# A change to a kernel

A Trainium2 kernel in raw Bass. Each change is traced through the code before it is run; then its result is given, and at the end why.

## The inputs

From the reference program:

~~~python
kernel_name = 'mk_seq_postln_d2_jaxref_r8_f1b02a'
~~~

The reference program's inputs, by name, type and shape:

~~~text
L0_attn_x: float32 [4, 1024, 128]
L0_attn_mask: int32 [4, 256]
L0_attn_Wq: float32 [128, 128]
L0_attn_bq: float32 [128]
L0_attn_Wk: float32 [128, 128]
L0_attn_bk: float32 [128]
L0_attn_Wv: float32 [128, 128]
L0_attn_bv: float32 [128]
L0_attn_Wo: float32 [128, 128]
L0_attn_bo: float32 [128]
L0_ffn_Wq: float32 [128, 2560]
L0_ffn_Wkv: float32 [128, 5120]
L0_ffn_Ws: float32 [128, 40]
L0_ffn_Wd: float32 [128, 40]
L0_ffn_Wo: float32 [64, 640]
L1_attn_Wq: float32 [128, 128]
L1_attn_bq: float32 [128]
L1_attn_Wk: float32 [128, 128]
L1_attn_bk: float32 [128]
L1_attn_Wv: float32 [128, 128]
L1_attn_bv: float32 [128]
L1_attn_Wo: float32 [128, 128]
L1_attn_bo: float32 [128]
L1_ffn_w_r: float32 [128, 1]
L1_ffn_b_r: float32 [1]
L1_ffn_W1: float32 [128, 512]
L1_ffn_b1: float32 [512]
L1_ffn_W2: float32 [512, 128]
L1_ffn_b2: float32 [128]
~~~

## The kernel

This version passes the check below. Parts that the changes do not touch are left out, as marked.

~~~python
import concourse.bass as bass
from concourse import mybir
from contextlib import ExitStack, nullcontext
F32 = mybir.dt.float32
F32R = mybir.dt.float32r
BF16 = mybir.dt.bfloat16
I32 = mybir.dt.int32
ALU = mybir.AluOpType
ACT = mybir.ActivationFunctionType
AX = mybir.AxisListType
P = 128
B, T, D = 4, 1024, 128
# ... lines 13 to 19 left out
    def __init__(self, eng, sem, base=0):
        self.eng, self.sem, self.base, self.n = eng, sem, base, 0
# ... lines 22 to 52 left out
        st.link(nc.vector.scalar_tensor_tensor(rs[:, :], half_step, 1.5, rs[:, :], ALU.add, ALU.mult))
        yield
    for half in range(2):
        for t in range(4 * half, 4 * half + 4):
            st.done(nc.vector.tensor_scalar(out[:, t, :], y[:, t, :], mv[:, t, 0:1], rs[:, t:t + 1],
                                            ALU.subtract, ALU.mult))
        yield
def layer_norm(nc, st, y, out, stats, mv, rs, tmp):
    st.settle()
    for _ in layer_norm_parts(nc, st, y, out, stats, mv, rs, tmp):
        pass
LN_PARTS = 8
LN_STEPS = 3 * NT + 3 + 9
class Signals:
    def __init__(self, nc):
        self.nc, self.held, self.handles = nc, ExitStack(), []
    def names(self, tag):
        def sem(name):
            self.handles.append(self.held.enter_context(self.nc.semaphore(tag + name)))
            return self.handles[-1]
        return sem
    def clear(self, eng):
        numbers = sorted(handle.num for handle in self.handles)
        first = 0
        for n in range(1, len(numbers) + 1):
            if n == len(numbers) or numbers[n] != numbers[n - 1] + 1:
                eng.sem_clear(range(numbers[first], numbers[n - 1] + 1))
                first = n
    def release(self):
        self.held.close()
class Programs:
    def sync(self, body):
        self.sync_body = body
    def gpsimd(self, body):
        self.gpsimd_body = body
    def scalar(self, body):
        self.scalar_body = body
    def tensor(self, body):
        self.tensor_body = body
    def vector(self, body):
        self.vector_body = body
SAFE_LOW, SAFE_HIGH = 1e-18, 1e18
def only_if(eng, flag):
    return eng.If(eng.value_load(flag[0:1, 2:3], min_val=0, max_val=1))
def safe_parts(nc, dve, judged, recips, ok, good):
    nc.vector.tensor_scalar(ok, recips, SAFE_LOW, None, ALU.is_ge).then_inc(judged, 1)
    yield
    dve.wait_ge(judged, 1)
    nc.vector.scalar_tensor_tensor(ok, recips, SAFE_HIGH, ok, ALU.is_le, ALU.mult).then_inc(judged, 1)
    yield
    dve.wait_ge(judged, 2)
    nc.vector.reduce_sum(good[:, 0:1], ok, AX.X).then_inc(judged, 1)
def turn_counts(nc, pe, judged, good, ident, row):
    pe.wait_ge(judged, 3)
    nc.tensor.matmul(row, good[:, 0:1], ident[:, :], start=True, stop=True).then_inc(judged, 1)
def raise_flag(nc, dve, judged, row, total, count, flag):
    dve.wait_ge(judged, 4)
    nc.vector.reduce_sum(total[0:1, 0:1], row, AX.X).then_inc(judged, 1)
    dve.wait_ge(judged, 5)
    nc.vector.tensor_scalar(flag, total[0:1, 0:1], float(count), None, ALU.is_lt).then_inc(judged, 1)
    dve.wait_ge(judged, 6)
class ExpertFront:
    NH, E, DH, TOP = 8, 5, 64, 3
    NG = 2 * NH
    HALF_W = 3 * DH // 2 * E
    GATE_STEPS = 2 + 4 + 2 * (E - 1) + 4 + 1 + 4
    HALVES = ((0, HALF), (HALF, T))
    def __init__(self, nc, ctx, signals, I, tag):
        NH, E, NG = self.NH, self.E, self.NG
        self.nc, self.I, self.tag = nc, I, tag
        held = lambda name, shape: ctx.enter_context(nc.sbuf_tensor(tag + name, shape, F32))
        self.picked, self.xT = held("picked", [P, 2, NT, NH * E]), held("xT", [P, T])
        self.base = self.end = nc.sbuf_base
        sb, sem = self.place, signals.names(tag)
        self.w = sb("w", [P, 2, 2, 2, self.HALF_W], F32R)
        self.raw_w = sb("raw_w", [P, 2, self.HALF_W])
        self.wg = sb("wg", [P, NG * E])
        self.xh, self.xl = sb("xh", [P, 2, T], F32R), sb("xl", [P, 2, T], F32R)
        self.gate = sb("gate", [P, NT, NG * E])
        self.g15 = sb("g15", [P, 2, NT, NH, 3, E])
# ... lines 133 to 138 stand in the diff
        size = 2 if dt == BF16 else 4
        for n in shape[1:]:
            size *= n
        self.end += -(-size // 32) * 32
        return tensor.ap()
    def load_gates(self, sp):
        at = self.NH * self.E
        sp.dma_start(self.wg[:, 0:at], self.I["L0_ffn_Ws"]).then_inc(self.w_in, 16)
        sp.dma_start(self.wg[:, at:], self.I["L0_ffn_Wd"]).then_inc(self.w_in, 16)
    def load_weights(self, sp, n, h):
# ... lines 149 to 156 stand in the diff
        self.nc.gpsimd.tensor_tensor(self.w[:, par, 1, :, :], self.raw_w[:, :, :], self.w[:, par, 0, :, :].bitcast(F32), ALU.subtract).then_inc(self.w_low, 1)
    def zero_beats(self):
        self.nc.gpsimd.memset(self.beats[:, :, :, :], 0.0).then_inc(self.clear, 1)
    def exps(self, r, bank):
        return self.nc.scalar.activation(self.gate[:, 4 * r:4 * r + 4, :], bank[:, 0:4 * self.NG * self.E].rearrange("p (t c) -> p t c", t=4), ACT.Exp, scale=-1.0)
    def split_high(self, b):
        for lo, hi in self.HALVES:
            self.nc.scalar.copy(self.xh[:, b % 2, lo:hi], self.xT[:, lo:hi]).then_inc(self.x_high, 1)
    def split_low(self, dve, b):
        for r, (lo, hi) in enumerate(self.HALVES):
            dve.wait_ge(self.x_high, 2 * b + r + 1)
            self.nc.vector.tensor_tensor(self.xl[:, b % 2, lo:hi], self.xT[:, lo:hi], self.xh[:, b % 2, lo:hi].bitcast(F32), ALU.subtract).then_inc(self.x_low, 1)
    def gate_parts(self, dve, b, shares_done=None):
        nc, gate, beats, mask, picked = self.nc, self.gate, self.beats, self.mask, self.picked
        NH, E, NG, DH = self.NH, self.E, self.NG, self.DH
        st = Steps(dve, self.steps, self.GATE_STEPS * b)
        gb = gate[:, :, :]
        st.done(nc.vector.tensor_scalar(gb, gb, 1.0, None, ALU.add))
        yield
        st.settle_apart()
        for t in range(0, NT, 2):
            st.done(nc.vector.reciprocal(gb[:, t:t + 2, :], gb[:, t:t + 2, :]))
            yield
        st.settle()
        g = gb.rearrange("p t (g e) -> p (t g) e", e=E)
        for e in range(E):
            for lo, hi, op in ((0, e, ALU.is_ge), (e + 1, E, ALU.is_gt)):
                if lo < hi:
                    st.done(nc.vector.tensor_tensor(beats[:, :, e, lo:hi], g[:, :, lo:hi], g[:, :, e:e + 1].broadcast_to([P, NT * NG, hi - lo]), op))
                    yield
        st.settle()
        for c in range(0, NT * NG, NT * NG // 4):
            some = slice(c, c + NT * NG // 4)
            st.done(nc.vector.reduce_sum(mask[:, some, :], beats[:, some, :, :], AX.X))
            yield
        st.settle()
        st.done(nc.vector.tensor_scalar(mask[:, :, :], mask[:, :, :], float(self.TOP), None, ALU.is_lt))
        yield
        st.settle()
        m = mask[:, :, :].rearrange("p (t s g) e -> p t s (g e)", t=NT, s=2)
        if shares_done is not None:
            dve.wait_ge(*shares_done)
        st.done(nc.vector.tensor_copy(picked[:, b % 2, :, :], m[:, :, 1, :]))
        yield
        by_head = lambda a: a.rearrange("p t (h e) -> p t h e", e=E)
        gs, gd = by_head(gb[:, :, 0:NH * E]), by_head(gb[:, :, NH * E:])
        laid = self.g15[:, b % 2, :, :, :, :]
        for j in (1, 2):
            st.done(nc.vector.tensor_tensor(laid[:, :, :, j, :], gs, by_head(m[:, :, 0, :]), ALU.mult))
            yield
        st.done(nc.vector.scalar_tensor_tensor(laid[:, :, :, 0, :], gd, float(DH) ** -0.5, by_head(m[:, :, 1, :]), ALU.mult, ALU.mult))
        st.settle()
        assert st.n == self.GATE_STEPS, st.n
def linear_into(nc, x_dram, out, ps, ident, I, place, signals, front):
    ctx = ExitStack()
    with ctx:
        sb = lambda name, shape, dt=F32: ctx.enter_context(nc.sbuf_tensor("a_" + name, shape, dt))
        sem = signals.names("a_")
        NJ = HD + 1
        SPENT = 4 * (4 * T + (B - 1) * NT * D)
        sb("hole", [P, (front.end - front.base - SPENT) // 4])
        relu, expo = sb("relu", [P, 2, T]), sb("expo", [P, 2, T])
        xs = sb("xs", [P, B * NT, D])
        wq, wk, wo = (sb(n, [P, D]) for n in ("wq", "wk", "wo"))
        wv = sb("wv", [P, HD, D])
        bq, bk, bv = sb("bq", [P, 1]), sb("bk", [P, 1]), sb("bv", [P, HD])
        bo_all = sb("bo_all", [P, D])
        sel, heads, spread = sb("sel", [P, HD, P]), sb("heads", [P, H]), sb("spread", [H, D])
        xT = sb("xT", [P, 2, T])
        q, k = sb("q", [P, 2, T]), sb("k", [P, 2, T])
        kv, scan, qscan = sb("kv", [P, 3, T]), sb("scan", [P, 3, T]), sb("qscan", [P, 3, T])
        den, share = sb("den", [P, NT * H]), sb("share", [P, NT * H])
        share_rows = sb("share_rows", [H, T])
        rden, vals = sb("rden", [P, T]), sb("vals", [P, T])
        xb, y = sb("xb", [P, 2, NT, D]), sb("y", [P, NT, D])
        stats, mv, rs, shift = sb("stats", [P, NT, 6]), sb("mv", [P, NT, 2]), sb("rs", [P, NT]), sb("shift", [P, NT])
        tmp = sb("tmp", [P, 2, NT])
        x_in = [sem(f"x_in{b}") for b in range(B)]
        ident_in, qk_in, sel_in, v_in, o_in, ones_rdy = map(sem, ("ident_in", "qk_in", "sel_in", "v_in", "o_in", "ones"))
        filled, used_act, used_dve = map(sem, ("filled", "used_act", "used_dve"))
# ... lines 237 to 270 left out
        def _(sp):
# ... lines 272 to 288 left out
            front.load_gates(sp)
            for n in range(2):
                front.load_weights(sp, n, n)
        @block.gpsimd
        def _(pool):
# ... lines 294 to 313 left out
            def scaled_scan(b, j):
# ... lines 315 to 318 left out
                elif s >= 3:
                    pool.wait_ge(acc_ps, b * HD + (j - 3 if j > 3 else j - 2))
                nc.gpsimd.tensor_tensor(qscan[:, s % 3, :], scan[:, s % 3, :], q[:, b % 2, :], ALU.mult).then_inc(qs_rdy, 1)
            for b in range(B):
                for j in range(NJ):
# ... lines 324 to 328 left out
                    if j == 7 and b in (1, 2):
                        front.low_weights(pool, b - 1, b - 1)
                    if j == 4 and b == B - 1:
                        pool.wait_ge(q_rdy, 2 * B)
                        front.zero_beats()
        @block.scalar
        def _(act):
            nc.scalar.preload_act_table(ACT.Exp)
            def piece(n, kind, b, half):
# ... lines 338 to 343 left out
                elif kind in ("q", "k"):
# ... lines 345 to 352 left out
                elif kind == "turn_next":
                    nc.scalar.copy(front.xT[:, cols], bank).then_inc(used_act, 1)
                elif kind == "gates":
# ... lines 356 to 358 left out
                    front.exps(half, bank).then_inc(used_act, 1)
                elif kind == "turn_share":
                    nc.scalar.copy(share_rows[:, cols], bank[0:H, :]).then_inc(used_act, 1)
                elif kind == "spread":
# ... lines 363 to 371 left out
            for b in range(B):
                for j in range(NJ):
# ... lines 374 to 376 left out
                    if j == 6 and b in (1, 2):
                        front.high_weights(act, b - 1, b - 1)
                    if j == 4 and b == B - 1:
                        act.wait_ge(*reads(index["turn_next", b, 1]))
                        front.split_high(0)
# ... lines 382 to 384 left out
        def _(pe):
            def piece(n, kind, b, half):
# ... lines 387 to 394 left out
                elif kind in ("q", "k"):
# ... lines 396 to 399 left out
                elif kind == "turn_next":
# ... lines 401 to 404 left out
                elif kind == "gates":
                    pe.wait_ge(*reads(index["turn_next", b, half]))
                    if half == 0:
                        pe.wait_ge(front.w_in, 16 * 2)
                    for j in range(4):
                        t = 4 * half + j
                        last = nc.tensor.matmul(bank[:, j * front.NG * front.E:(j + 1) * front.NG * front.E], front.xT[:, t * P:(t + 1) * P], front.wg[:, :], start=True, stop=True)
                elif kind == "den":
# ... lines 413 to 415 left out
                elif kind == "turn_share":
# ... lines 417 to 420 left out
                elif kind == "spread":
                    pe.wait_ge(*reads(index["turn_share", b, half]))
                    last = nc.tensor.matmul(bank, spread[:, :], share_rows[:, half * HALF:(half + 1) * HALF], start=True, stop=True)
                elif kind == "project":
# ... lines 425 to 465 left out
        def _(dve):
# ... lines 467 to 539 left out
            for b in range(B):
                for j in range(NJ):
# ... lines 542 to 557 left out
                    if j == 5 and b == B - 1:
                        front.split_low(dve, 0)
                        dve.wait_ge(*reads(index["gates", b, 1]))
                        dve.wait_ge(front.clear, 1)
                        gates = front.gate_parts(dve, 0)
# ... lines 563 to 579 left out
def switch_attention(nc, x, kept, ps, ident, I, place, signals, past, front, lead, recips, with_max, tag):
    NH, E, DH, TOP = 8, 5, 64, 3
    ED = E * DH
    U = 2 * NT
    HD2 = DH // 2
    HALF_W = 3 * HD2 * E
# ... lines 586 to 589 left out
    with ctx:
        sb = lambda name, shape, dt=F32: ctx.enter_context(nc.sbuf_tensor(tag + name, shape, dt))
        sem = signals.names(tag)
        out = x
        ready = front is not None
        if not ready:
            front = ExpertFront(nc, ctx, signals, I, tag)
        sb("front", [P, (front.end - front.base) // 4])
        w, wg, xh, xl, g15, picked, xT = front.w, front.wg, front.xh, front.xl, front.g15, front.picked, front.xT
        gated = sb("gated", [P, 2, 2, HALF_W])
# ... lines 600 to 619 left out
        if with_max:
            mx, neg_max = sb("mx", [P, NT]), sb("neg_max", [1, T])
            max_ps, max_rdy, neg_ps, neg_rdy = map(sem, ("max_ps", "max", "neg_ps", "neg"))
        w_in, w_low, clear, x_low, steps = front.w_in, front.w_low, front.clear, front.x_low, front.steps
        wo_in, x_kept = sem("wo_in"), sem("x_kept")
        xT_ps, xT_sb, gate_ps, gate_exp = map(sem, ("xT_ps", "xT_sb", "gate_ps", "gate_exp"))
        proj_ps, mult, tok_rdy = map(sem, ("proj_ps", "mult", "tok_rdy"))
        turn_ps, high_rdy, k_low, q_low = map(sem, ("turn_ps", "high", "k_low", "q_low"))
        swapped = [sem("swapped0"), sem("swapped1")]
        score_ps, exp_rdy, pv_done, psum_rdy = map(sem, ("score_ps", "exp", "pv", "psum_rdy"))
        sum_sb, sumT_ps = map(sem, ("sum_sb", "sumT_ps"))
        acc_sb, sum_ps, recip_rdy, accT_ps, o_rdy = map(sem, ("acc_sb", "sum_ps", "recip_rdy", "accT_ps", "o_rdy"))
        share_rdy, zT_ps, zT_sb, y_rdy = map(sem, ("share_rdy", "zT_ps", "zT_sb", "y_rdy"))
        z_rdy = [sem("z_rdy0"), sem("z_rdy1")]
        norm_steps = sem("norm_steps")
        moments, newton, normed, z_last = map(sem, ("moments", "newton", "normed", "z_last"))
        proj_b = [ps[:, 0, :], ps[:, 1, :], ps[:, 6, :], ps[:, 7, :]]
        turn_b, acc_b = ps[:, 2, :], ps[:, 3, :]
        last_b = [ps[:, 2 + k, :] for k in range(6)] + [ps[:, k, :] for k in range(4)]
        sum_b = ps[:, 1, 0:2 * P]
        score_b = [ps[:, i:i + 2, :].rearrange("p a n -> p (a n)") for i in (4, 6)]
        MULT0, TOK0, EXP0, PV0, PSUM0, SUM0 = 2, 2, 2, 4, NT - 1, 2
        ACC0 = ACCT0 = SUMT0 = O0 = SHARE0 = Z0 = ZT0 = 1
        SHARES = NT * E
        MOMENT_STEPS, NEWTON_STEPS = 2 * NT + 2, 14
        GATE_STEPS = front.GATE_STEPS
        OUT_STEPS = 10
        Z_COPIES = 8
        WAYS = len(proj_b)
        def picked_of(b, h):
            return picked[:, b % 2, :, h * E:(h + 1) * E]
        def batches(eng, body):
            for b in range(B):
                body(b, b == 0, b == B - 1)
        def run_periods(eng, period):
            def batch(b, first, last):
                for h in range(NH):
                    period(b * NH + h, b, h, h % 2,
                           before=(b - 1, NH - 1) if h == 0 else (b, h - 1),
                           ahead=(h + 2) % NH,
                           start=first and h == 0,
                           has_next=not (last and h == NH - 1),
                           projecting=not (last and h >= NH - 2),
                           splitting=not (last and h + 3 >= NH),
                           slots=slots_of(b, h, first, last),
                           norm_last=not first,
                           gates_next=not last)
            batches(eng, batch)
        def lead_pieces(n, p):
            return () if lead is None else lead.AT.get((n - (B * NH - 2), p), ())
        def last_z(half):
            return probs[:, 2 * half:2 * half + 2, :].rearrange("p a n -> p (a n)")[:, 0:3 * HALF].rearrange("p (k n) -> p k n", k=3)
        def last_y(half):
            return psum[:, half, 0:HALF]
        SLOTS = ("2A", "2B", "3A", "3B")
        def slots_of(b, h, first, last):
            if h == 0 and not last:
                return {slot: ("prepare", b + 1, k) for k, slot in enumerate(SLOTS)}
            if 1 <= h <= 3 and not first:
                return {slot: ("out", b - 1, k) for slot, k in zip(SLOTS, range(4 * (h - 1), min(4 * h, OUT_STEPS)))}
            return {}
        def copies_before(b, k):
            return Z_COPIES * b + k - k // 5
        block = ctx.enter_context(place)
        @block.sync
        def _(sp):
            if kept is not None:
                sp.dma_start(kept[:, :, :], x[:, :, :]).then_inc(x_kept, 16)
            if not ready:
                front.load_gates(sp)
                for n in range(2):
                    front.load_weights(sp, n, n)
            for e in range(E):
                at = DH * (e % 2)
                sp.dma_start(wo[at:at + DH, e // 2, :], I["L0_ffn_Wo"][:, e * D:(e + 1) * D]).then_inc(wo_in, 16)
            front.load_weights(sp, 2, 2)
            def swap_keys(n):
                sp.wait_ge(k_low, n + 1)
                for at in (0, DH):
                    other = DH - at
# ... lines 700 to 709 stand in the diff
                sp.wait_ge(proj_ps, U * B * NH)
                sp.wait_ge(tok_rdy, TOK0 + NT * B * NH)
                lead.load(sp)
                lead.lay_first(sp)
        @block.gpsimd
        def _(pool):
            if past is not None:
                past.clear(pool)
            pool.sem_inc(psum_rdy, PSUM0)
            for half in range(2):
                pool.sem_inc(z_rdy[half], Z0)
            nc.gpsimd.memset(ones[:, :], 1.0).then_inc(clear, 1)
            if not ready:
                front.zero_beats()
            def add_probs(n, par, i):
                pool.wait_ge(exp_rdy, EXP0 + NT * n + i + 1)
                if i == 1:
                    pool.wait_ge(sum_ps, SUM0 + n - 1)
                    prev = probs[:, 0, :]
                else:
                    pool.wait_ge(psum_rdy, PSUM0 + (NT - 1) * n + i - 1)
                    prev = psum[:, par, :]
                nc.gpsimd.tensor_tensor(psum[:, par, :], prev, probs[:, i % 4, :], ALU.add).then_inc(psum_rdy, 1)
            def add_share(half, n, b, h):
                pool.wait_ge(share_rdy, SHARE0 + SHARES * n + SHARES // 2 * (half + 1))
                if h == 0:
                    pool.sem_inc(z_rdy[half], 1)
                    return
                pool.wait_ge(z_rdy[half], Z0 + n)
                some = slice(half * (NT // 2), (half + 1) * (NT // 2))
                zf, sf = (a.rearrange("p t e d -> p (t e d)") for a in (z[b % 2][:, some, :, :], share[:, some, :, :]))
                nc.gpsimd.tensor_tensor(zf, zf, sf, ALU.add).then_inc(z_rdy[half], 1)
            def period(n, b, h, par, before, ahead, start, has_next, projecting, splitting, slots, norm_last, gates_next):
                for i in range(1, NT):
                    add_probs(n, par, i)
                    if i == 3 and norm_last and h == 6:
# ... lines 746 to 752 stand in the diff
            def inverse_roots(b):
                pool.wait_ge(moments, MOMENT_STEPS * (b + 1))
                st = Steps(pool, newton, NEWTON_STEPS * b)
                var, half_step = tmp[:, 0, :], tmp[:, 1, :]
                for _ in range(3):
                    st.link(nc.gpsimd.tensor_tensor(half_step, rs[:, :], rs[:, :], ALU.mult))
                    st.link(nc.gpsimd.tensor_tensor(half_step, half_step, var, ALU.mult))
                    st.link(nc.gpsimd.tensor_scalar(half_step, half_step, -0.5, 1.5, ALU.mult, ALU.add))
                    st.link(nc.gpsimd.tensor_tensor(rs[:, :], half_step, rs[:, :], ALU.mult))
                st.link(nc.gpsimd.tensor_tensor(shift[:, :], mv[:, :, 0], rs[:, :], ALU.mult))
                st.done(nc.gpsimd.tensor_scalar(shift[:, :], shift[:, :], -1.0, None, ALU.mult))
                assert st.n == NEWTON_STEPS, st.n
            for n in range(2 if ready else 0, 3):
                front.low_weights(pool, n, n % 2)
            run_periods(pool, period)
            add_share(1, B * NH - 2, B - 1, NH - 2)
            if lead is not None:
                pool.wait_ge(proj_ps, U * B * NH)
                pool.wait_ge(tok_rdy, TOK0 + NT * B * NH)
                lead.values(pool)
                pool.wait_ge(pv_done, PV0 + NT * B * NH)
        @block.scalar
        def _(act):
            nc.scalar.preload_act_table(ACT.Exp)
            act.sem_inc(exp_rdy, EXP0)
            act.sem_inc(acc_sb, ACC0)
            act.sem_inc(share_rdy, SHARE0)
            def high_weights(n, par):
                if not (isinstance(n, int) and n < 2):
                    act.wait_ge(proj_ps, U * (n - 1))
                front.high_weights(act, n, par)
            def turned_x(b, r):
                act.wait_ge(xT_ps, 2 * b + r + 1)
                if r == 0 and not (isinstance(b, int) and b == 0):
                    act.wait_ge(x_low, 2 * b)
                    act.wait_ge(normed, NT * max(b - 2, 0))
                lo, hi = HALVES[r]
                nc.scalar.copy(xT[:, lo:hi], turn_b).then_inc(xT_sb, 1)
            def gate_exps(b, r):
                act.wait_ge(gate_ps, 2 * b + r + 1)
                if not (isinstance(b, int) and b == 0):
                    act.wait_ge(steps, GATE_STEPS * b)
                front.exps(r, turn_b).then_inc(gate_exp, 1)
            def split_x(b):
                act.wait_ge(xT_sb, 2 * b + 2)
                if b >= 2:
                    act.wait_ge(proj_ps, U * NH * (b - 1))
                front.split_high(b)
            def copy_keys(n, par):
                act.wait_ge(turn_ps, 2 * n + 1)
                nc.scalar.copy(kk[:, par, 0, 0, :], turn_b).then_inc(high_rdy, 1)
            def copy_queries(n, par):
                act.wait_ge(turn_ps, 2 * n + 2)
                nc.scalar.copy(qq[:, par, 0, :], turn_b).then_inc(high_rdy, 1)
            def copy_acc(n):
                act.wait_ge(pv_done, PV0 + NT * (n + 1))
                act.wait_ge(accT_ps, ACCT0 + n)
                nc.scalar.copy(acc[:, :], acc_b).then_inc(acc_sb, 1)
            def gated_share(n, b, h, ts):
                if ts[0] == 0:
                    act.wait_ge(o_rdy, O0 + n + 1)
                    if h == 0:
                        act.wait_ge(zT_ps, ZT0 + OUT_STEPS * max(b - 1, 0))
                if ts[0] % 4 == 0:
                    act.wait_ge(z_rdy[ts[0] // 4], Z0 + n)
                for t in ts:
                    dst = z[b % 2][:, t, :, :] if h == 0 else share[:, t, :, :]
                    for e in range(E):
                        nc.scalar.activation(dst[:, e, :], o[:, t, :], ACT.Copy, scale=picked[:, b % 2, t, h * E + e:h * E + e + 1]).then_inc(share_rdy, 1)
            def copy_sums(n):
                act.wait_ge(sum_ps, SUM0 + n + 1)
                act.wait_ge(sumT_ps, SUMT0 + n)
                nc.scalar.copy(sums, sum_b).then_inc(sum_sb, 1)
            def finish_norm(b):
                if kept is not None and b == 0:
                    act.wait_ge(x_kept, 16)
                act.wait_ge(newton, NEWTON_STEPS * (b + 1))
                for t in range(NT):
                    nc.scalar.activation(out[:, b * NT + t, :], y[:, t, :], ACT.Identity, bias=shift[:, t:t + 1], scale=rs[:, t:t + 1]).then_inc(normed, 1)
            def copy_out(b, k):
                if k % 5 == 4:
                    return
                act.wait_ge(zT_ps, ZT0 + OUT_STEPS * b + k + 1)
                if k % 5 == 3:
                    nc.scalar.copy(yT, turn_b).then_inc(zT_sb, 1)
                else:
                    n_rows = min(P, ED - k % 5 * P)
                    nc.scalar.copy(zT[0:n_rows, k % 5, :], turn_b[0:n_rows, :]).then_inc(zT_sb, 1)
            def probabilities(n, i):
                act.wait_ge(score_ps, NT * n + i + 1)
                act.wait_ge(pv_done, PV0 + NT * n + i - 3)
                act.wait_ge(psum_rdy, PSUM0 + (NT - 1) * n + (max(i - 4, 1) if i >= 4 else i - 3))
                nc.scalar.activation(probs[:, i % 4, :], score_b[i % 2], ACT.Exp).then_inc(exp_rdy, 1)
            def copy_slot(slots, name):
                if name in slots:
                    kind, b, k = slots[name]
                    if kind == "out":
                        copy_out(b, k)
                    elif k < 2:
                        turned_x(b, k)
                    else:
                        gate_exps(b, k - 2)
            def period(n, b, h, par, before, ahead, start, has_next, projecting, splitting, slots, norm_last, gates_next):
                for p in range(NT // 2):
                    if p == 0 and has_next:
                        copy_keys(n + 1, 1 - par)
                    if p >= 2:
                        copy_slot(slots, f"{p}A")
                    for i in (2 * p, 2 * p + 1):
                        probabilities(n, i)
                        if p >= 2 and i % 2:
                            copy_slot(slots, f"{p}B")
                        if p >= 2 and not start:
                            gated_share(n - 1, *before, (2 * i - 8, 2 * i - 7))
                    if p == 0 and not start:
                        copy_acc(n - 1)
                        copy_sums(n - 1)
                    if p == 0 and has_next:
                        copy_queries(n + 1, 1 - par)
                    if p == 0 and h == 1 and gates_next:
# ... lines 873 to 879 stand in the diff
                act.sem_inc(gate_exp, 2)
            else:
                for r in range(2):
                    turned_x(0, r)
                for r in range(2):
                    gate_exps(0, r)
                split_x(0)
                for n in range(2):
                    high_weights(n, n)
            high_weights(2, 0)
            copy_keys(0, 0)
            copy_queries(0, 0)
            run_periods(act, period)
            last_n = B * NH - 1
            copy_acc(last_n)
            copy_sums(last_n)
            for k in range(6 if lead is None else 0):
                act.wait_ge(zT_ps, ZT0 + OUT_STEPS * (B - 1) + k + 1)
                n_rows = min(P, ED - k % 3 * P)
                nc.scalar.copy(last_z(k // 3)[0:n_rows, k % 3, :], last_b[k][0:n_rows, :]).then_inc(zT_sb, 1)
            for half in range(2 if lead is None else 0):
                act.wait_ge(zT_ps, ZT0 + OUT_STEPS * (B - 1) + 7 + half)
                nc.scalar.copy(last_y(half), last_b[6 + half]).then_inc(zT_sb, 1)
        @block.tensor
        def _(pe):
            pe.sem_inc(pv_done, PV0)
            pe.sem_inc(sum_ps, SUM0)
            pe.sem_inc(sumT_ps, SUMT0)
            pe.sem_inc(accT_ps, ACCT0)
            pe.sem_inc(zT_ps, ZT0)
            def prepare(b, k):
                r = k % 2
                if k == 2:
                    pe.wait_ge(xT_sb, 2 * b + 2)
                    pe.wait_ge(w_in, 16 * 2)
                for j in range(4):
                    t = 4 * r + j
                    if k < 2:
                        last = nc.tensor.transpose(turn_b[:, j * P:(j + 1) * P], x[:, b * NT + t, :], ident[:, :])
                    else:
                        last = nc.tensor.matmul(turn_b[:, j * NG * E:(j + 1) * NG * E], xT[:, t * P:(t + 1) * P], wg[:, :], start=True, stop=True)
                last.then_inc(xT_ps if k < 2 else gate_ps, 1)
            def prepared(b, k):
# ... lines 923 to 929 stand in the diff
                    u = 2 * t + j
                    pe.wait_ge(mult, MULT0 + max(U * n + u - WAYS + 1, 0))
                    if t == 2 and j == 1 and n >= 3:
                        pe.wait_ge(sum_sb, n - 2)
                    if u % WAYS >= 2 and n >= 2:
                        pe.wait_ge(exp_rdy, EXP0 + NT * (n - 2) + t - 1)
                    for i, (a, part) in enumerate(((xh, 0), (xl, 0), (xh, 1))):
                        last = nc.tensor.matmul(proj_b[u % WAYS][:, 0:HALF_W], a[:, x_of % 2, t * P:(t + 1) * P], w[:, par, part, j, :], start=(i == 0), stop=(i == 2))
                    last.then_inc(proj_ps, 1)
            def turn_keys(n):
                pe.wait_ge(tok_rdy, TOK0 + NT * (n + 1))
                pe.wait_ge(q_low, n)
                pe.wait_ge(o_rdy, O0 + max(n - 2, 0))
                turn(n, 1)
            def turn_queries(n):
                pe.wait_ge(k_low, n + 1)
                turn(n, 0)
            def turn(n, j):
                for p in range(NT // 2):
                    last = nc.tensor.transpose(turn_b[:, p * P:(p + 1) * P], tok[:, n % 4, j, 2 * p:2 * p + 2, :].rearrange("p a d -> p (a d)"), ident[:, :])
                last.then_inc(turn_ps, 1)
            def scores(n, par, i, has_next):
                if i == 0:
                    pe.wait_ge(q_low, n + 1)
                    pe.wait_ge(swapped[par], 32 * (n // 2 + 1))
                if i % 2 or i == 0 and with_max:
                    pe.wait_ge(mult, MULT0 + min(U * (n + 2) + 4 * (i // 2 + 1), U * B * NH))
                if i == 0:
                    if with_max:
                        query_max(n, par, has_next)
                pe.wait_ge(exp_rdy, EXP0 + NT * n + i - 1)
                for c, (k_part, q_part) in enumerate(SPLIT):
                    for side, (lo, hi) in enumerate(HALVES):
                        rows = slice(DH * side, DH * side + DH)
                        last = nc.tensor.matmul(score_b[i % 2][:, lo:hi], kk[rows, par, k_part, (side + i) % 2, i // 2 * P:(i // 2 + 1) * P], qq[rows, par, q_part, :],
                                                start=(c == 0), stop=(c == 2 and not with_max))
                if with_max:
                    for lo, hi in HALVES:
                        last = nc.tensor.matmul(score_b[i % 2][:, lo:hi], ones[0:1, :], neg_max[:, lo:hi], start=False, stop=True)
                last.then_inc(score_ps, 1)
            def query_max(n, par, has_next):
                pe.wait_ge(exp_rdy, EXP0 + NT * n)
                for qt in range(NT):
                    if qt >= 2:
                        pe.wait_ge(max_rdy, NT * n + qt - 1)
                    rows = slice(DH * (qt // 4), DH * (qt // 4) + DH)
                    for side, (lo, hi) in enumerate(HALVES):
                        for c, (k_part, q_part) in enumerate(SPLIT):
                            last = nc.tensor.matmul(score_b[qt % 2][:, lo:hi], qq[rows, par, q_part, qt % 4 * P:(qt % 4 + 1) * P], kk[rows, par, k_part, side, :],
                                                    start=(c == 0), stop=(c == 2))
                    last.then_inc(max_ps, 1)
                pe.wait_ge(max_rdy, NT * (n + 1))
                if has_next:
                    pe.wait_ge(k_low, n + 2)
                for half in range(2):
                    if half:
                        pe.wait_ge(neg_rdy, 2 * n + 1)
                    for j in range(4):
                        last = nc.tensor.matmul(turn_b[0:1, j * P:(j + 1) * P], mx[:, 4 * half + j:4 * half + j + 1], ident[:, :], start=True, stop=True)
                    last.then_inc(neg_ps, 1)
                pe.wait_ge(neg_rdy, 2 * n + 2)
            def products(n, par, i):
                pe.wait_ge(exp_rdy, EXP0 + NT * n + i + 1)
                if i == 0:
                    pe.wait_ge(acc_sb, ACC0 + n)
                for half, (lo, hi) in enumerate(HALVES):
                    last = nc.tensor.matmul(acc_b[DH * half:DH * half + DH, :], tok[:, n % 4, 2, i, :], probs[:, i % 4, lo:hi], start=(i == 0), stop=(i == NT - 1))
                last.then_inc(pv_done, 1)
            def sum_probs(n, par):
                pe.wait_ge(psum_rdy, PSUM0 + (NT - 1) * (n + 1))
                pe.wait_ge(mult, MULT0 + min(U * (n + 3) + 4, U * B * NH))
                for j in range(4):
                    last = nc.tensor.matmul(sum_b[32 * j:32 * j + 32, :], ones[:, 0:32], psum[:, par, j * 2 * P:(j + 1) * 2 * P], start=True, stop=True)
                last.then_inc(sum_ps, 1)
            def turn_sums(n):
                pe.wait_ge(sum_sb, n + 1)
                for j in range(2):
                    last = nc.tensor.transpose(turn_b[:, j * P:(j + 1) * P], sums[:, j * P:(j + 1) * P], ident[:, :])
                last.then_inc(sumT_ps, 1)
            def turn_acc(n):
# ... lines 1010 to 1014 left out
            def project_out_step(b, k):
# ... lines 1016 to 1024 left out
                elif kind == 3:
# ... lines 1026 to 1037 left out
            def slot(slots, name, n):
                if name in slots:
# ... lines 1040 to 1043 left out
                    elif kind == "prepare":
# ... lines 1045 to 1056 left out
            def period(n, b, h, par, before, ahead, start, has_next, projecting, splitting, slots, norm_last, gates_next):
                for p in range(NT // 2):
# ... lines 1059 to 1084 left out
                    for k in lead_pieces(n, p):
                        if k == 0:
                            pe.wait_ge(mult, MULT0 + U * B * NH)
# ... lines 1088 to 1113 left out
            pe.wait_ge(mult, MULT0 + U * B * NH)
# ... lines 1115 to 1137 left out
        def _(dve):
# ... lines 1139 to 1141 left out
            def gate_parts(b):
                dve.wait_ge(gate_exp, 2 * b + 2)
                return front.gate_parts(dve, b, (share_rdy, SHARE0 + SHARES * NH * (b - 1)) if b >= 2 else None)
            def gate_part(n, b, h, t, j):
# ... lines 1146 to 1148 left out
                dve.wait_ge(proj_ps, U * n + u + 1)
                g = g15[:, b % 2, t, h, :, :]
                shape = lambda a: a.rearrange("p (j d e) -> p j d e", j=3, e=E)
                nc.vector.tensor_tensor(shape(gated[:, t % 2, j, :]), shape(proj_b[u % WAYS][:, 0:HALF_W]),
# ... lines 1153 to 1159 left out
            def sum_experts(n, t):
                dve.wait_ge(mult, MULT0 + U * n + 2 * t + 2)
# ... lines 1162 to 1229 left out
            def period(n, b, h, par, before, ahead, start, has_next, projecting, splitting, slots, norm_last, gates_next):
# ... lines 1231 to 1234 left out
                for p in range(NT // 2):
# ... lines 1236 to 1256 left out
                    if gates_next and h == 1 and p == 2:
                        front.split_low(dve, b + 1)
# ... lines 1259 to 1271 left out
            if not ready:
                front.split_low(dve, 0)
# ... lines 1274 to 1293 left out
def rotary_attention(nc, x, out, ps, ident, I, place, signals, tag):
# ... lines 1295 to 1307 left out
    with ctx:
        sb = lambda name, shape, dt=F32: ctx.enter_context(nc.sbuf_tensor(tag + name, shape, dt))
        sem = signals.names(tag)
# ... lines 1311 to 1346 left out
        heads_dram = nc.dram_tensor(tag + "heads", [B, 2, H, 4, HD, T], F32).ap()
# ... lines 1348 to 1445 left out
        def _(pe):
# ... lines 1447 to 1457 left out
            def piece(index, kind, half, b):
# ... lines 1459 to 1473 left out
                for j in range(4):
# ... lines 1475 to 1477 left out
                    elif kind == "turn_out":
                        last = nc.tensor.transpose(cols, ao[:, t, :], ident[:, :])
                    elif kind == "v":
                        last = nc.tensor.matmul(cols, xT[:, t * P:(t + 1) * P], wv[:, :], start=True, stop=True)
                    elif kind == "project_out":
# ... lines 1483 to 1543 left out
            def batch(b, first, last):
                at = pieces(b, first, last)
                for i in range(BS):
# ... lines 1547 to 1549 left out
                    elif not first:
# ... lines 1551 to 1561 left out
        def _(dve):
# ... lines 1563 to 1571 left out
            def piece(index, kind, half, b):
# ... lines 1573 to 1578 left out
                elif kind == "turn_out":
                    nc.vector.tensor_copy(aoT[:, cols], bank).then_inc(used, 1)
                elif kind == "v":
                    nc.vector.tensor_tensor(v[:, bass.ds(b * NT + 4 * half, 4), :], tiles, b_all[:, 0, :].unsqueeze(1).broadcast_to([P, 4, D]), ALU.add).then_inc(used, 1)
                elif kind == "project_out":
# ... lines 1584 to 1586 left out
                elif kind in ("q", "k"):
# ... lines 1588 to 1687 left out
class RotaryLead:
# ... lines 1689 to 1694 left out
    def __init__(self, nc, signals, x, ps, ident, I, tag):
# ... lines 1696 to 1698 left out
        sem, sb = signals.names(tag), self.place
# ... lines 1700 to 1716 left out
        self.heads = nc.dram_tensor(tag + "heads", [B, 2, H, 4, HD, T], F32).ap()
# ... lines 1718 to 1749 left out
    def lay_out(self, sp, b, groups, laid, js=(0, 1)):
# ... lines 1751 to 1758 left out
        G, par = self.G, g % 2
# ... lines 1760 to 1783 left out
    def take(self, dve, k):
# ... lines 1785 to 1790 left out
        elif kind == "v":
# ... lines 1792 to 1794 left out
        elif kind in ("q", "k"):
# ... lines 1796 to 1816 left out
def rotary_led(nc, x, ps, ident, place, signals, lead, tail, ahead, recips, flag, tag):
# ... lines 1818 to 1831 left out
    with ctx:
        sb = lead.place
        sem = signals.names(tag)
# ... lines 1835 to 1924 left out
        def _(pe):
            pe.sem_inc(score_ps, ONE + SC)
            pe.sem_inc(pv_done, ONE + STEPS)
            def piece(index, kind, half, b, turned=0):
# ... lines 1929 to 1941 left out
                for j in range(4):
# ... lines 1943 to 1945 left out
                    elif kind == "turn_out":
                        last = nc.tensor.transpose(cols, ao[:, t, :], ident[:, :])
                    elif kind == "v":
                        last = nc.tensor.matmul(cols, xT[:, t * P:(t + 1) * P], wv[:, :], start=True, stop=True)
                    elif kind == "project_out":
# ... lines 1951 to 2016 left out
        def _(dve):
# ... lines 2018 to 2020 left out
            def piece(index, kind, half, b):
# ... lines 2022 to 2027 left out
                elif kind == "turn_x":
                    nc.vector.tensor_copy(xT[:, cols], bank).then_inc(used, 1)
                elif kind == "turn_out":
                    nc.vector.tensor_copy(aoT[:, cols], bank).then_inc(used, 1)
                elif kind == "v":
                    nc.vector.tensor_tensor(v[:, bass.ds(b * NT + 4 * half, 4), :], tiles, b_all[:, 0, :].unsqueeze(1).broadcast_to([P, 4, D]), ALU.add).then_inc(used, 1)
                elif kind == "project_out":
# ... lines 2035 to 2037 left out
                elif kind in ("q", "k"):
# ... lines 2039 to 2121 left out
        sem = signals.names(tag)
# ... lines 2123 to 2387 left out
    sem = signals.names("redo_")
# ... lines 2389 to 2468 left out
def program(nc, I, out_dram):
    ctx = ExitStack()
    with ctx:
# ... lines 2472 to 2475 left out
        kept = nc.dram_tensor("r1_kept", [P, B * NT, D], F32).ap()
        linear, middle, depth = (Signals(nc) for _ in range(3))
        with ExitStack() as held:
            recips = held.enter_context(nc.sbuf_tensor("recips", [P, RotaryLead.COUNTS + B * H * NT], F32))
            front = ExpertFront(nc, held, middle, I, "b_")
            linear_into(nc, I["L0_attn_x"], r1, ps, ident, I, nc.Block(), linear, front)
            expert, rotary, ending = Programs(), Programs(), Programs()
            lead = RotaryLead(nc, middle, r1, ps, ident, I, "c_")
            tail = switch_attention(nc, r1, kept, ps, ident, I, nullcontext(expert), middle, linear, front, lead, recips[:, 0:lead.COUNTS], False, "b_")
# ... lines 2485 to 2547 left out
def kernel(**inputs):
# ... lines 2549 to 2563 left out
    for name, value in given.items():
        a = _np.ascontiguousarray(value)
        arrays[f"in_{name}"] = a
        aps[name] = nc.dram_tensor(f"in_{name}", a.shape, _mybir.dt.from_np(a.dtype), kind="ExternalInput").ap()
    out = nc.dram_tensor("out", (B, T, D), F32, kind="ExternalOutput").ap()
# ... lines 2569 to 2571 left out
~~~

## The check

Each version is built for the chip and then run in the instruction-level simulator with its race detector on. The run must end, and the outputs must be finite and agree with the reference within bounds. A version can fail by a data race, a semaphore race, a deadlock, NaN or inf, wrong values, a read of memory that it has not written, or a refusal by the build. The simulator fills memory that was never written with NaN and refuses most reads of bytes that still belong to an earlier tile.

## Change 1, to the kernel above

~~~diff
--- before.py
+++ after.py
@@ -133,6 +133,8 @@
         self.beats = sb("beats", [P, NT * NG, E, E], BF16)
         self.mask = sb("mask", [P, NT * NG, E])
         self.w_in, self.raw_in, self.w_high, self.w_low = map(sem, ("w_in", "raw_in", "w_high", "w_low"))
+        self.w_kept, self.w_back = ([sem(f"{name}{par}") for par in range(2)] for name in ("w_kept", "w_back"))
+        self.split_w = nc.dram_tensor(tag + "split_w", [NH, P, 2, 2, self.HALF_W], F32).ap()
         self.clear, self.x_high, self.x_low, self.steps = map(sem, ("clear", "x_high", "x_low", "steps"))
     def place(self, name, shape, dt=F32):
         tensor = self.nc.alloc_sbuf_tensor_at(self.tag + name, shape, dt, offset=self.end)
@@ -149,8 +151,23 @@
         if n:
             sp.wait_ge(self.w_low, n)
         sp.dma_start(self.raw_w[:, :, :], self.I["L0_ffn_W"][h]).then_inc(self.raw_in, 16)
+    def keep_weights(self, sp, n):
+        sp.wait_ge(self.w_low, n + 1)
+        sp.dma_start(self.split_w[n], self.w[:, n % 2, :, :, :].bitcast(F32)).then_inc(self.w_kept[n % 2], 16)
+    def reload_weights(self, sp, n):
+        if n == self.NH:
+            for par in range(2):
+                sp.wait_ge(self.w_kept[par], 16 * self.NH // 2)
+        sp.dma_start(self.w[:, n % 2, :, :, :].bitcast(F32), self.split_w[n % self.NH]).then_inc(self.w_back[n % 2], 16)
+    def weights_ready(self, pe, n):
+        if n < self.NH:
+            pe.wait_ge(self.w_low, n + 1)
+        else:
+            pe.wait_ge(self.w_back[n % 2], 16 * ((n - self.NH) // 2 + 1))
     def high_weights(self, act, n, par):
         act.wait_ge(self.raw_in, 16 * (n + 1))
+        if n >= 2:
+            act.wait_ge(self.w_kept[par], 16 * (n // 2))
         self.nc.scalar.copy(self.w[:, par, 0, :, :], self.raw_w[:, :, :]).then_inc(self.w_high, 1)
     def low_weights(self, pool, n, par):
         pool.wait_ge(self.w_high, n + 1)
@@ -700,10 +717,18 @@
                     sp.dma_start(kk[at:at + DH, n % 2, :, 1, :].bitcast(F32), kk[other:other + DH, n % 2, :, 0, :].bitcast(F32)).then_inc(swapped[n % 2], 16)
             def batch(b, first, last):
                 for h in range(NH):
-                    if not (last and h + 3 >= NH):
-                        front.load_weights(sp, b * NH + h + 3, (h + 3) % NH)
+                    n = b * NH + h
+                    if n + 3 < NH:
+                        front.load_weights(sp, n + 3, n + 3)
+                    if n + 2 < NH:
+                        front.keep_weights(sp, n + 2)
+                    if NH <= n + 3 < B * NH:
+                        sp.wait_ge(proj_ps, U * (n + 2))
+                        front.reload_weights(sp, n + 3)
                     if not (last and h == NH - 1):
                         swap_keys(b * NH + h + 1)
+            for n in range(2):
+                front.keep_weights(sp, n)
             swap_keys(0)
             batches(sp, batch)
             if lead is not None:
@@ -746,7 +771,7 @@
                         inverse_roots(b - 1)
                     if i == 1 and n >= 2:
                         add_share(1, n - 2, *((b, h - 2) if h >= 2 else (b - 1, NH - 2 + h)))
-                    if i == 5 and splitting:
+                    if i == 5 and n + 3 < NH:
                         front.low_weights(pool, n + 3, 1 - par)
                     if i == 7 and not start:
                         add_share(0, n - 1, *before)
@@ -873,7 +898,7 @@
                         split_x(b + 1)
                     if p == 1 and h == 7 and norm_last:
                         finish_norm(b - 1)
-                    if p == 1 and splitting:
+                    if p == 1 and n + 3 < NH:
                         high_weights(n + 3, 1 - par)
             if ready:
                 act.sem_inc(xT_sb, 2)
@@ -923,7 +948,7 @@
                 pe.wait_ge(xT_sb if k < 2 else gate_exp, 2 * b + k % 2 + 1)
             def project(n, par, t, x_of, new_x):
                 if t == 0:
-                    pe.wait_ge(w_low, n + 1)
+                    front.weights_ready(pe, n)
                 if t % 4 == 0 and new_x:
                     pe.wait_ge(x_low, 2 * x_of + t // 4 + 1)
                 for j in range(2):
~~~

### Trace

1. The hunks, in order.
 - Front constructor: four new semaphores, `w_kept0/1` and `w_back0/1`, and a DRAM tensor `split_w` [8, 128, 2, 2, 480] in F32. SBUF offsets stay the same.
 - New methods `keep_weights`, `reload_weights` and `weights_ready`; `high_weights` gains a `w_kept[par]` wait for n >= 2.
 - Sync program of `switch_attention`: raw loads only for n+3 < 8, keeps for n = 0..7, reloads for n = 8..31 behind a `proj_ps` wait.
 - Pool and scalar periods: `low_weights` and `high_weights` run only for n+3 < 8.
 - PE `project`: the `w_low` wait becomes `weights_ready`.

2. Shapes and legality. HALF_W = 3·64//2·5 = 480. `self.w[:, n % 2, :, :, :]` is [128, 2, 2, 480], 7680 contiguous bytes per partition. `split_w[n]` has the same shape. Both sides of each DMA are F32 after `.bitcast(F32)`, so there is no cast, and the Trainium skill ties only casting, accumulating and transposing DMAs to a particular issuing engine. The destination form `.bitcast(F32)` over an F32R tile also stands in `swap_keys` for `kk`, which the PE then reads. The bits that return are those the scalar copy and the pool subtract wrote, so F32R values stay exact. The operands are legal.

3. Is every byte of `split_w` written before it is read? `high_weights` fills part 0 of `w[:, par]`, and `low_weights` fills part 1 over both j. `keep_weights(n)` waits `w_low >= n + 1`, and `low_weights` waits `w_high >= n + 1` first, so both parts are complete. Keeps issued: n = 0, 1 before `swap_keys(0)`, then n+2 for n = 0..5, giving 2..7. All eight rows are written once. Before reload 8, sp waits `w_kept[par] >= 16 * 8 // 2` = 64 on each parity, which is the sum of keeps 0, 2, 4, 6 and of 1, 3, 5, 7. Later reloads follow that wait on the same sequencer and read rows nobody rewrites. The DRAM read-after-write is closed by completion counts, not by queue order.

4. Could a keep still be reading `w` when the slot is rewritten?
 - n = 2 (par 0): `w_kept[0] >= 16`, keep 0 landed.
 - n = 3 (par 1, passed as 1 - 0): `w_kept[1] >= 16`, keep 1 landed.
 - n = 6: 48, keeps 0, 2, 4. n = 7: 48, keeps 1, 3, 5.
 - The pool write of part 1 follows through `w_high`.
 - Reload 8 overwrites the slot keep 6 read, and reload 9 the slot keep 7 read; both are behind the 64-waits.
 Nothing is left open here.

5. Could a reload overwrite weights the PE still uses? At sync index n, sp waits `proj_ps >= U * (n + 2)`, U = 16. For n = 5 that is 112, projections 0..6, and slot 0 was last used by 6. For n = 6 it is 128, projections 0..7, and slot 1 was last used by 7. In the middle, n = 14 reloads 17 behind 256, projections 0..15. Last, n = 28 reloads 31 behind 480, projections 0..29. The former user of slot (n+3)%2 is n+1 each time, and `last.then_inc(proj_ps, 1)` sits on the matmul. The skill states that matmuls complete in program order.

6. PE side. For n = 8 the wait is `w_back[0] >= 16`, for 9 `w_back[1] >= 16`, for 10 `w_back[0] >= 32`, for 31 `w_back[1]` >= 16·(23//2+1) = 192. Each parity gets 12 reloads, 192 in all. Row `n % 8` matches head h, since n = 8b + h. For n < 8 the old `w_low` wait stands.

7. Can two DMAs in flight share a semaphore, the hazard the skill warns of? Reloads 8 and 10 share `w_back[0]`; 10 issues after `proj_ps` reaches 144, which needs projection 8, which waited for 16. Keeps 0 and 2 share `w_kept[0]`; keep 2 waits `w_low >= 3`, and low 2 follows high 2, which waited for 16. Keep 6 likewise sits behind the 48-wait of high 6. On parity 1, keep 3 is behind high 3's 16. At most one DMA per semaphore is in flight, so the counts are unambiguous.

8. Deadlock at the start, front already made. Weights 0 and 1 were split in the linear phase, so keeps 0 and 1 go at once. `high_weights(2, 0)` needs `proj_ps >= 16`, raw 2 (issued before the keeps) and `w_kept[0] >= 16`; none waits on sp beyond that. Without a ready front, raw 1 waits `w_low >= 1`, raw 2 waits 2, both supplied by high/low 0 and 1, which have no kept wait. Keeps then follow. This start also closes.

9. Deadlock in the split phase. At n = 0, load 3 waits `w_low >= 3` and keep 2 waits the same 3, so no new requirement arises. This repeats to n = 4. At n = 5, keep 7 needs `w_low >= 8`: low 7 runs in period 4 at i = 5, behind high 7 (period 4, p = 1), which needs raw 7 (sync n = 4, before `swap_keys(5)`) and `w_kept[1] >= 48` (keep 5, sync n = 3). Period 4 needs `swap_keys(4)`, issued at sync n = 3. No edge points back to `swap_keys(6)`.

10. Deadlock in the reload phase: sp waits `U * (n + 2)` before `swap_keys(n + 1)`. Is that later than the swap could otherwise run? The swap waits `k_low >= n + 2`, which lies behind the tokens of projection n+1. `scores` in period n-1 at i = 7 also waits `mult` up to U·(n+1)+16. So projection n+1 completes during period n-1, before scores n+1 need the swap. Reload n+3 precedes that swap, while by the same waits projection n+3 belongs to period n+1. There is no cycle.

11. Orders that leave with the removed splitting for n >= 8. The PE loses `w_low` from pool but keeps `psum_rdy` in `sum_probs`; pool loses `w_high` from act but waits `exp_rdy` in every `add_probs`; act loses its own `proj_ps` wait but has `score_ps` on each `probabilities`, and `split_x` keeps its explicit `proj_ps` wait. Raw loads keep `w_low >= n`, so `raw_w` is not overwritten early. `lead.load` and `lead.values` remain behind `proj_ps >= 512`. That implies projection 31, hence all `w_back` waits.

12. Counts and clearing. The new semaphores come from `signals.names`, so `Signals.clear` covers them. All 64 of each `w_kept` are waited by sp, and all 192 of each `w_back` by the PE. The total of semaphores and the tags of other fronts are in left-out lines, so neither can be formed; the growth is four semaphores per front.

13. Weighing. No fault was found in the printed lines. The riskiest new access is reload 8 writing slot 0 and reading `split_w[0]`. It is closed by `sp.wait_ge(proj_ps, U * (n + 2))` together with the two waits at 64 in `reload_weights`. What remains is the unseen semaphore total and names. The forecast is a pass.

Verdict before the run: it passes the check (chance of passing: 88 in 100).

### Result

The version passed the check. It also gave the right result on a Trainium2 chip.

## Why change 1 passed

A near version deadlocked:

~~~text
DeadlockException: Deadlock detected!
simulate(): machine quiescent with 8 timeline(s) still parked — deadlock:
  Core 0: SP waits for an instruction of its own.
  The program has branches, so an instruction said to be still to come may never run.
  Core 0: SP is stuck at I-1603 (DMACopy, kernel.py:161): b_w_kept1 (Sem105) is 48 and must be >= 64. SP I-1605 (DMACopy, kernel.py:156) would add 16, but comes 1 instruction after this wait, on the same engine.
[cut]
~~~

From that version to this one:

~~~diff
--- before.py
+++ after.py
@@ -721,9 +721,9 @@
                     if n + 3 < NH:
                         front.load_weights(sp, n + 3, n + 3)
-                    elif n + 3 < B * NH:
+                    if n + 2 < NH:
+                        front.keep_weights(sp, n + 2)
+                    if NH <= n + 3 < B * NH:
                         sp.wait_ge(proj_ps, U * (n + 2))
                         front.reload_weights(sp, n + 3)
-                    if n + 2 < NH:
-                        front.keep_weights(sp, n + 2)
                     if not (last and h == NH - 1):
                         swap_keys(b * NH + h + 1)
~~~

It holds. `reload_weights(8)` first waits for `w_kept[par] >= 16 * self.NH // 2`, which is 64 on each parity. The odd 64 is made of keeps 1, 3, 5 and 7.

Keep 7 and reload 8 are issued in the same sync trip, n = 5: n + 2 = 7 is below 8, and n + 3 = 8 passes `NH <= n + 3`. This version places `front.keep_weights(sp, n + 2)` before the reload. Keep 7 needs only `w_low >= 8`. Its raw load was issued at trip n = 4, and high 7 and low 7 run in period 4, which needs no later sync instruction. So both counts reach 64.

The near version issued the reload first. Its message shows this exactly: `b_w_kept1` stands at 48 (keeps 1, 3, 5) and must be >= 64, while the SP DMACopy that would add 16 comes one instruction later on the same engine. The message does not complain of the even count, and keep 6 had been issued at n = 4.

The deciding rule comes from the code and the message: a sequencer cannot pass a wait whose missing increment comes only from its own later instruction. Overwriting is guarded separately by `sp.wait_ge(proj_ps, U * (n + 2))`. The version also gave the right result on the chip.

The trace in hindsight. The forecast was right. 

Steps 3 and 9 decided it: the sum of 64 on each parity, and keep 7 traced back through low 7, high 7 and raw 7 with no edge to later sync work. Neither says outright that keep 7 stands before reload 8 in trip n = 5, which is the order the near version broke, so the closest risk was closed only by implication. Step 13 ranked reload 8 as the riskiest access, which is the right place.

Step 12 left open the semaphore total and the names, because those lines are left out. The pass settles both for this build.

To carry over. When a change adds a wait for the sum of several DMA completions on the queue that also issues those DMAs, find the trip in which the last contributor and the wait meet, and check that the contributor is issued first.
